# Gated cross-attention block with a routed mixture-of-experts feed-forward layer

A Trainium2 kernel in raw Bass, and a series of changes to it. Each change is traced through the code, then its result is given.

The first part runs over NG groups of 128 positions for all B batches: scores, masked softmax with its maximum, attention added into `x_all`, and second-norm statistics; each group's rows are then stored to `residual_rows` in DRAM. With B = 4, S = 1024, D = 256 and E = 8 there are NG = 8 groups, NT = 32 token tiles, ROW = 266 and COLS = 55. Vector builds one-hot tables in the bytes that `x_all` leaves free, and PE turns them into lists of tokens sorted by expert. The second part loops over the sorted tiles: Pool gathers rows, PE multiplies them by the expert's weights as high and low halves, Scalar and Vector apply the gate and the residual, and Pool scatters the result. Every order between engines and DMA queues is an explicit semaphore wait.

## The inputs

The reference program's inputs, by name, type and shape:

~~~text
x: float32 [4, 1024, 256]
ctx_1024: float32 [4, 77, 256]
fside_1xSxS2_0: float32 [1, 1024, 77]
g_xattn: float32 [1]
g_ffn: float32 [1]
L0_xattn_W1: float32 [256, 256]
L0_xattn_b1: float32 [256]
L0_xattn_W2: float32 [256, 256]
L0_xattn_b2: float32 [256]
L0_ffn_router_w: float32 [256, 8]
L0_ffn_router_b: float32 [8]
L0_ffn_w1: float32 [8, 256, 2048]
L0_ffn_w2: float32 [8, 1024, 256]
~~~

## The kernel

This version passes the check below. Parts that the changes do not touch are left out, as marked.

~~~python
from contextlib import ExitStack
import concourse.bass as bass
from concourse import mybir
FP32 = mybir.dt.float32
FP32R = mybir.dt.float32r
I32 = mybir.dt.int32
FP16 = mybir.dt.float16
ALU = mybir.AluOpType
ACT = mybir.ActivationFunctionType
AX = mybir.AxisListType
P = 128
def flamingo_block(nc, x, ctx_kv, mask, g_xattn, g_ffn, w1, b1, w2, b2, router_w, router_b, e_w1, e_w2, out):
    B, S, D = x.shape
    KEYS = ctx_kv.shape[1]
    E, _, F2 = e_w1.shape
    F = F2 // 2
    DC = D // P
    NG = S // P
    N = B * S
    NT = N // P
    KB = B * KEYS
    EPS = 1e-5
    SCALE = float(D) ** -0.5
    XW = D + E
    ROW = XW + 2
    KW = KEYS + E
    MIN_TILES = 3
    PIECES = 3
    PW = F2
    EW = PIECES * PW
    MAXT = NT + MIN_TILES * (E - 1)
    COLS = MAXT + 2
    HALF = 512
    HC = HALF // P
    HT = NT // 2
    FIRST = 3
    RES = 4
    RW = D + 1
    assert N <= 4096 and B % 2 == 0
    assert DC == 2 and F == 2 * HALF and (F // P) * D == PW and D * F2 == DC * P * PW
    x_groups = x.rearrange("b (s p) d -> s p b d", p=P)
    mask_groups = mask.rearrange("a (s p) k -> p (a s) k", p=P)
    out_rows = out.rearrange("b s d -> (b s) d")
    rows = nc.dram_tensor("residual_rows", (N, ROW), FP32).ap()
# ... lines 45 to 48 left out
    with ExitStack() as top:
        def buffers(stack, make):
            return lambda name, shape, dt=FP32: stack.enter_context(make(name, shape, dt))
        sb = buffers(top, nc.sbuf_tensor)
        def sem(name):
            return top.enter_context(nc.semaphore(name))
# ... lines 55 to 63 left out
        part1 = ExitStack()
        sb1 = buffers(part1, nc.sbuf_tensor)
        ps1 = buffers(part1, nc.psum_tensor)
        x_stack = ExitStack()
        x_all = buffers(x_stack, nc.sbuf_tensor)("x_all", [P, NG, B, ROW])
        x_stack.close()
        slot_iota = sb1("slot_iota", [P, P, NT], FP16)
        col_iota = sb1("col_iota", [P, COLS, NT], FP16)
        slot_hot = sb1("slot_hot", [P, P, NT], FP16)
        col_hot = sb1("col_hot", [P, COLS, NT], FP16)
        sb1("x_rest", [P, NG * B * ROW - NT * (P + COLS)])
        mask_in = sb1("mask_in", [P, NG, KEYS])
        mask_c = sb1("mask_c", [P, 2, B, KEYS])
        bias_c = sb1("bias_c", [P, KB])
        keys_t = sb1("keys_t", [P, DC, B, KW])
        values = sb1("values", [KEYS, B, XW])
        router_c = sb1("router_c", [P, DC, E])
        router_b_all = sb1("router_b_all", [P, E])
        bn1 = sb1("bn1", [P, NG, B, 6])
        mv1 = sb1("mv1", [P, NG, B, 2])
        rstd1 = sb1("rstd1", [P, NG, B])
        bn2 = sb1("bn2", [P, 2, B, 6])
        mv2 = sb1("mv2", [P, 2, B, 2])
        rstd2 = sb1("rstd2", [P, NG, B])
        var_eps1 = sb1("var_eps1", [P, NG, B])
        var_eps2 = sb1("var_eps2", [P, 2, B])
        minus_half = sb1("minus_half", [P, 3 * B])
        x_t = sb1("x_t", [P, 2, DC, B * P])
        masked = sb1("masked", [P, 2, B, KEYS])
        neg_max = sb1("neg_max", [P, 2, B])
        probs = sb1("probs", [P, 2, B, KEYS])
# ... lines 95 to 157 left out
        xt_lo = sb2("xt_lo", [P, DC, P], FP32R)
        silu = sb2("silu", [P, 2, HALF])
        hidden = sb2("hidden", [P, 2, HALF])
        ht_hi = sb2("ht_hi", [P, 2, HALF], FP32R)
        ht_lo = sb2("ht_lo", [P, 2, HALF], FP32R)
        out_tile = sb2("out_tile", [P, D])
        out_last = sb2("out_last", [P, D])
        pa = [ps2(f"pa{j}", [P, HALF]) for j in range(2)]
        pg = [ps2(f"pg{j}", [P, HALF]) for j in range(2)]
        ph = [ps2(f"ph{j}", [P, HALF]) for j in range(2)]
        py = ps2("py", [P, HALF])
        px = ps2("px", [P, HALF])
        part2.close()
# ... lines 171 to 173 left out
        b_loaded = sem("b_loaded")
        gates_loaded = sem("gates_loaded")
        router_loaded = sem("router_loaded")
        router_b_loaded = sem("router_b_loaded")
        mask_loaded = sem("mask_loaded")
        x_loaded = [sem(f"x_loaded{g}") for g in range(NG)]
        first_stored = sem("first_stored")
        rows_stored = sem("rows_stored")
        piece_loaded = sem("piece_loaded")
        consts_ready = sem("consts_ready")
        tanh_ready = sem("tanh_ready")
        w2t_psum = sem("w2t_psum")
        w2t_ready = sem("w2t_ready")
# ... lines 187 to 261 left out
        W_CHUNK = PW // 2
        EARLY = 5
        QUARTERS = 4
        QW = PW // QUARTERS
        N_CHUNK = PIECES * PW // W_CHUNK
        block = top.enter_context(nc.Block())
        @block.sync
        def _(sp):
            sp.dma_start(w2_in[:], w2.rearrange("(c p) d -> p c d", p=P)).then_inc(w2_loaded, 16)
            sp.dma_start(ctx_in[:], ctx_kv.rearrange("b k d -> k b d")).then_inc(ctx_loaded, 16)
            sp.dma_start(w1_in[:], w1.rearrange("(c p) d -> p c d", p=P)).then_inc(w1_loaded, 16)
            for g in range(NG):
                sp.dma_start(x_all[:, g, :, 0:D], x_groups[g]).then_inc(x_loaded[g], 16)
            for k in range(PIECES):
                if k:
                    sp.wait_ge(piece_loaded, 16 * k)
                at = staging[:, k * PW:(k + 1) * PW]
                if k < DC:
                    sp.dma_start(at, e_w1_pieces[k]).then_inc(piece_loaded, 16)
                else:
                    sp.dma_start(at.rearrange("p (c n) -> p c n", n=D), e_w2_pieces[0]).then_inc(piece_loaded, 16)
            for g in range(NG):
                sp.wait_ge(rstd2_ready, g + 1)
                sp.dma_start(rows_groups[g], x_all[:, g]).then_inc(first_stored if g < FIRST else rows_stored, 16)
            sp.wait_ge(first_stored, 16 * FIRST)
            sp.wait_ge(rows_stored, 16 * (NG - FIRST))
            sp.wait_ge(gate_ready, 1)
            with nc.allow_non_contiguous_dma(reason="one gate per row"):
                for b in range(B):
                    sp.dma_start(rows_gate[b], gate[:].rearrange("p (s b o) -> p s b o", b=B, o=1)[:, :, b]).then_inc(gate_stored, 16)
            for p in range(PIECES, E * PIECES):
                e, k = divmod(p, PIECES)
                sp.wait_ge(w_ready, p + 1 - PIECES)
                sp.wait_ge(piece_loaded, 16 * p)
                at = staging[:, k * PW:(k + 1) * PW]
                if k < DC:
                    sp.dma_start(at, e_w1_pieces[e * DC + k]).then_inc(piece_loaded, 16)
                else:
                    sp.dma_start(at.rearrange("p (c n) -> p c n", n=D), e_w2_pieces[e]).then_inc(piece_loaded, 16)
        @block.gpsimd
        def _(pool):
            step = [0]
            def link(instruction):
                step[0] += 1
                instruction.then_inc(pool_step, 1)
                pool.wait_ge(pool_step, step[0])
            link(nc.gpsimd.memset(ident[:], 0.0))
            nc.gpsimd.affine_select(out=ident[:], in_=ident[:], compare_op=ALU.not_equal, fill=1.0, base=0,
                                    pattern=[[-1, P]], channel_multiplier=1).then_inc(consts_ready, 1)
            nc.gpsimd.memset(mean_of[:], 1.0 / D)
            nc.gpsimd.memset(minus_half[:], -0.5).then_inc(consts_ready, 1)
# ... lines 313 to 321 left out
            for h in range(2):
                nc.gpsimd.iota(token_of[:, :, h * (B // 2):(h + 1) * (B // 2)], [[P, NG], [S, B // 2]],
                               base=h - (1 - h) * (N // 2), channel_multiplier=1,
                               allow_small_or_imprecise_dtypes=True).then_inc(consts_ready, 1)
            def norm1(first_group, end_group):
                n = (end_group - first_group) * B
                at = slice(first_group, end_group)
                pool.wait_ge(mv1_ready, end_group)
                link(nc.gpsimd.tensor_scalar(var_eps1[:, at], mv1[:, at, :, 1], EPS, None, ALU.add))
                nc.gpsimd.tensor_tensor(out=rstd1[:, at], in0=var_eps1[:, at],
                                        in1=minus_half[:, 0:n].rearrange("p (g b) -> p g b", b=B),
                                        op=ALU.pow).then_inc(rstd1_ready, end_group - first_group)
            def mask1(g):
                if g == 0:
                    pool.wait_ge(mask_loaded, 16)
                    pool.wait_ge(bias_ready, 1)
                if g >= 2:
                    pool.wait_ge(masked_ready, g - 1)
                nc.gpsimd.tensor_tensor(out=mask_c[:, g % 2], in0=bias_c[:].rearrange("p (b k) -> p b k", b=B),
                                        in1=mask_in[:, g:g + 1, :].to_broadcast([P, B, KEYS]),
                                        op=ALU.add).then_inc(mask_c_ready, 1)
            def norm2(g):
                r = g % 2
                pool.wait_ge(mv2_ready, g + 1)
                link(nc.gpsimd.tensor_scalar(var_eps2[:, r], mv2[:, r, :, 1], EPS, None, ALU.add))
                link(nc.gpsimd.tensor_tensor(out=rstd2[:, g], in0=var_eps2[:, r], in1=minus_half[:, 0:B], op=ALU.pow))
                nc.gpsimd.tensor_copy(x_all[:, g, :, XW + 1], rstd2[:, g])
                nc.gpsimd.tensor_tensor(out=x_all[:, g, :, XW], in0=mv2[:, r, :, 0], in1=rstd2[:, g],
                                        op=ALU.mult).then_inc(rstd2_ready, 1)
                link(nc.gpsimd.tensor_tensor(out=logit_tmp[:], in0=x_all[:, g, :, D:XW],
                                             in1=rstd2[:, g].unsqueeze(2).to_broadcast([P, B, E]), op=ALU.mult))
                if g == 0:
                    pool.wait_ge(router_b_loaded, 16)
                nc.gpsimd.tensor_tensor(out=logits[:, g * B:(g + 1) * B], in0=logit_tmp[:],
                                        in1=router_b_all[:].unsqueeze(1).to_broadcast([P, B, E]),
                                        op=ALU.add).then_inc(logits_ready, 1)
            def low0(c):
                pool.wait_ge(w_hi_ready, c + 1)
                at = slice(c * W_CHUNK, (c + 1) * W_CHUNK)
                lo = nc.gpsimd.tensor_tensor(out=w_lo[:, at], in0=staging[:, at], in1=w_hi[:, at].bitcast(FP32),
                                             op=ALU.subtract)
                if c % 2:
                    lo.then_inc(w_ready, 1)
            for g in range(EARLY - 1):
                norm1(g, g + 1)
# ... lines 367 to 369 left out
            for i in range(NG + 2):
                if 2 <= i + 1 < NG:
                    mask1(i + 1)
                if i < NG - EARLY:
                    norm1(EARLY + i, EARLY + i + 1)
                if 0 <= i - 2 < NG:
                    norm2(i - 2)
                if 0 <= i - 1 < N_CHUNK:
                    low0(i - 1)
                if i == NG - 1:
                    pool.wait_ge(first_stored, 16 * FIRST)
                    nc.gpsimd.iota(slot_iota[:], [[1, P], [0, NT]], base=0, channel_multiplier=0,
                                   allow_small_or_imprecise_dtypes=True)
                    nc.gpsimd.iota(col_iota[:], [[1, COLS], [0, NT]], base=0, channel_multiplier=0,
                                   allow_small_or_imprecise_dtypes=True).then_inc(iotas_ready, 1)
            def gather_rows(t, index):
                pool.indirect_dma_start(x_sorted[:], None, rows, bass.IndirectOffsetOnAxis(ap=index, axis=0),
                                        bounds_check=last_row(t), oob_is_err=False).then_inc(gathered, 16)
            def last_row(t):
                return N - 1 if isinstance(t, int) else pool.snap((t >> 6) + (N - 1))
            pool.wait_ge(gate_stored, 16 * B)
            pool.wait_ge(lists_ready, 1)
            for t in range(3):
                if t:
                    pool.wait_ge(xnorm_ready, t)
                    pool.wait_ge(res_ready, t)
                gather_rows(t, idx_gather[:, t:t + 1])
            pool.wait_ge(lists_ready, 3)
            pool.wait_ge(tables_ready, 1)
            last_tile = pool.value_load(last_sorted[:, 0:1], min_val=E * MIN_TILES - 1, max_val=MAXT - 1)
            total = pool.snap(last_tile + 1)
            def index_copies(t):
                pool.wait_ge(gathered, t * 16 + 32)
                if not (isinstance(t, int) and t == 1):
                    pool.wait_ge(scattered, t * 16 - 16)
                nc.gpsimd.tensor_copy(idx_now[:, 0:1], idx_gather[:, bass.ds(t + 2, 1)]).then_inc(idx_now_ready, 1)
                nc.gpsimd.tensor_copy(idx_now[:, 1:2], idx_scatter[:, bass.ds(t - 1, 1)]).then_inc(idx_now_ready, 1)
                pool.wait_ge(idx_now_ready, t * 2)
            def scatter(t, tile_rows):
                limit = last_row(t)
                pool.wait_ge(out_ready, t + 2)
                pool.indirect_dma_start(out_rows, bass.IndirectOffsetOnAxis(ap=idx_now[:, 1:2], axis=0), tile_rows[:],
                                        None, bounds_check=limit, oob_is_err=False).then_inc(scattered, 16)
            def low_part(t):
                piece = pool.value_load(tile_piece[:, bass.ds(t, 1)], min_val=0, max_val=E * PIECES - 1)
                with pool.If(piece > 0):
                    src = pool.snap((piece % PIECES) * PW)
                    dst = pool.snap(((piece // PIECES) & 1) * EW + src)
                    pool.wait_ge(w_hi_ready, piece + (N_CHUNK - PIECES + 1))
                    for q in range(QUARTERS):
                        lo = nc.gpsimd.tensor_tensor(out=w_lo[:, bass.ds(dst + q * QW, QW)],
                                                     in0=staging[:, bass.ds(src + q * QW, QW)],
                                                     in1=w_hi[:, bass.ds(dst + q * QW, QW)].bitcast(FP32),
                                                     op=ALU.subtract)
                    lo.then_inc(w_ready, 1)
            def tile(t):
                index_copies(t)
                pool.wait_ge(xnorm_ready, t + 2)
                pool.wait_ge(res_ready, t + 2)
                gather_rows(t + 2, idx_now[:, 0:1])
                scatter(t - 1, out_tile)
                low_part(t)
            low_part(0)
            tile(1)
            with pool.Fori(2, total) as t:
                tile(t)
            pool.wait_ge(scattered, last_tile * 16)
            nc.gpsimd.tensor_copy(idx_now[:, 1:2], idx_scatter[:, bass.ds(last_tile, 1)]).then_inc(idx_now_ready, 1)
            pool.wait_ge(idx_now_ready, last_tile * 2 + 1)
            scatter(last_tile, out_last)
            pool.wait_ge(gathered, total * 16 + 32)
            pool.wait_ge(scattered, total * 16)
        @block.scalar
        def _(act):
            with nc.allow_non_contiguous_dma(reason="small vectors"):
                act.dma_start(b1_in[:], b1.rearrange("(c p) -> p c", p=P)).then_inc(b_loaded, 16)
# ... lines 446 to 451 left out
            act.wait_ge(ctxt_psum, 1)
            nc.scalar.copy(ctx_t[:, 0], ps_s[0][:, 0:KB]).then_inc(ctxt_ready[0], 1)
            act.wait_ge(gates_loaded, 32)
            nc.scalar.activation(tanh_g[:], gates_in[:], ACT.Tanh).then_inc(tanh_ready, 1)
            act.wait_ge(m_psum, 1)
            nc.scalar.copy(m_t[:], ps_p[:].rearrange("p (c d) -> p c d", c=DC)).then_inc(mt_ready, 1)
            def copy_xt(g):
                act.wait_ge(xt1_psum, g + 1)
                if g >= 2:
                    act.wait_ge(scores_psum, g - 1)
                for k in range(DC):
                    last = nc.scalar.copy(x_t[:, g % 2, k], ps_xt[k][:])
                last.then_inc(xt1_ready, 1)
# ... lines 465 to 469 left out
            nc.scalar.mul(keys_t[:, 0, :, 0:KEYS], ps_p[:, 0:KB].rearrange("p (b k) -> p b k", b=B), SCALE
                          ).then_inc(keys_ready, 1)
            def high0(c):
                if c % 2 == 0:
                    act.wait_ge(piece_loaded, 16 * (c // 2 + 1))
                at = slice(c * W_CHUNK, (c + 1) * W_CHUNK)
                nc.scalar.copy(w_hi[:, at], staging[:, at]).then_inc(w_hi_ready, 1)
            def copy_pt(g):
                act.wait_ge(pt_psum, g + 1)
                if g >= 2:
                    act.wait_ge(attn_psum, B * (g - 1))
                nc.scalar.copy(probs_t[:, g % 2], ps_p[0:KEYS, :]).then_inc(pt_ready, 1)
            def softmax(g):
                r = g % 2
                act.wait_ge(max_ready, g + 1)
                if g >= 2:
                    act.wait_ge(pt_psum, g - 1)
                    act.wait_ge(inv_ready, g - 1)
                for b in range(B):
                    last = nc.scalar.activation(probs[:, r, b], masked[:, r, b], ACT.Exp, bias=neg_max[:, r, b:b + 1],
                                                accum_out=prob_sum[:, r, b:b + 1])
                last.then_inc(probs_ready, 1)
            for i in range(NG + 1):
                if i + 1 < NG:
                    copy_xt(i + 1)
                if 0 <= i - 1 < NG:
                    copy_pt(i - 1)
                if i < NG:
                    softmax(i)
                if i < N_CHUNK:
                    high0(i)
            act.wait_ge(centered, 1)
            nc.scalar.activation(work_e[:], work_b[:], ACT.Exp).then_inc(gate_exp, 1)
            act.wait_ge(tab_psum, 1)
            nc.scalar.copy(tables[:], ps_p[0:4, 0:P]).then_inc(tables_ready, 1)
            act.wait_ge(tables_ready, 1)
            last_tile = act.value_load(last_sorted[:, 0:1], min_val=E * MIN_TILES - 1, max_val=MAXT - 1)
            total = act.snap(last_tile + 1)
            def x_high(t):
                act.wait_ge(xt_psum, t + 1)
                nc.scalar.copy(xt_hi[:], px[:, 0:D].rearrange("p (k n) -> p k n", k=DC)).then_inc(xhi_ready, 1)
            def residual_copy(t):
                act.wait_ge(gathered, t * 16 + 16)
                act.wait_ge(gathered, t * 16 + 16)
                nc.scalar.copy(residual[:, bass.ds((t & (RES - 1)) * RW, RW)], x_sorted[:, 0:RW]).then_inc(res_ready, 1)
            def gate_half(t, j, start):
                act.wait_ge(up_psum[j], t + 1)
                if not start:
                    act.wait_ge(hidden_ready[j], t)
                nc.scalar.activation(silu[:, j], pa[j][:], ACT.Silu).then_inc(silu_ready[j], 1)
            def h_high(t, j, start):
                act.wait_ge(ht_psum[j], t + 1)
                if not start:
                    act.wait_ge(down_psum[j], t + j)
                nc.scalar.copy(ht_hi[:, j], ph[j][:]).then_inc(hhi_ready[j], 1)
            residual_copy(0)
            x_high(0)
            def tile(t, start):
                gate_half(t, 0, start)
                residual_copy(t + 1)
                act.wait_ge(up_psum[1], t + 1)
                x_high(t + 1)
                gate_half(t, 1, start)
                piece = act.value_load(tile_piece[:, bass.ds(t, 1)], min_val=0, max_val=E * PIECES - 1)
                first = act.value_load(tile_first[:, bass.ds(t, 1)], min_val=0, max_val=MAXT)
                h_high(t, 0, start)
                with act.If(piece > 0):
                    slot = ((piece // PIECES) & 1) * EW
                    src = (piece % PIECES) * PW
                    act.wait_ge(down_psum[1], first + 1)
                    act.wait_ge(piece_loaded, (piece + 1) * 16)
                    act.wait_ge(piece_loaded, (piece + 1) * 16)
                    nc.scalar.copy(w_hi[:, bass.ds(slot + src, PW)], staging[:, bass.ds(src, PW)]).then_inc(w_hi_ready, 1)
                h_high(t, 1, start)
# ... lines 544 to 547 left out
        def _(dve):
            def stats1(g):
                dve.wait_ge(x_loaded[g], 16)
                for b in range(B):
                    last = nc.vector.bn_stats(bn1[:, g, b], x_all[:, g, b, 0:D])
                last.then_inc(bn1_ready, 1)
                dve.wait_ge(bn1_ready, g + 1)
                for b in range(B):
                    last = nc.vector.bn_aggr(mv1[:, g, b], bn1[:, g, b])
                last.then_inc(mv1_ready, 1)
# ... lines 558 to 592 left out
            nc.vector.tensor_scalar(keys_t[:, 1, :, 0:KEYS], ps_o[1][:, 0:KB].rearrange("p (b k) -> p b k", b=B), SCALE,
                                    None, ALU.mult).then_inc(keys_ready, 1)
            dve.wait_ge(bias_psum, 1)
            nc.vector.tensor_scalar(bias_c[:], ps_s[1][:, 0:KB], SCALE, None, ALU.mult).then_inc(bias_ready, 1)
            stats1(4)
            def router_values():
                dve.wait_ge(vr_psum, 1)
                nc.vector.tensor_scalar(values[:, :, D:XW], ps_l[0:KEYS, 16:16 + B * E].rearrange("p (b e) -> p b e", b=B),
                                        tanh_g[0:KEYS, 0:1], None, ALU.mult).then_inc(vr_ready, 1)
            def mask_and_max(g):
                r = g % 2
                scored = ps_s[r][:, 0:B * KW].rearrange("p (b k) -> p b k", b=B)
                dve.wait_ge(scores_psum, g + 1)
                dve.wait_ge(mask_c_ready, g + 1)
                if g >= 2:
                    dve.wait_ge(probs_ready, g - 1)
                dve.wait_ge(rstd1_ready, g + 1)
                for b in range(B):
                    last = nc.vector.scalar_tensor_tensor(out=masked[:, r, b], in0=scored[:, b, 0:KEYS],
                                                          scalar=rstd1[:, g, b:b + 1], in1=mask_c[:, r, b],
                                                          op0=ALU.mult, op1=ALU.add)
                last.then_inc(masked_ready, 1)
                nc.vector.tensor_copy(x_all[:, g, :, D:XW], scored[:, :, KEYS:KW]).then_inc(x_logits_ready, 1)
                dve.wait_ge(masked_ready, g + 1)
                nc.vector.tensor_reduce(neg_max[:, r], masked[:, r], AX.X, ALU.max, negate=True).then_inc(max_ready, 1)
            def invert_sums(g):
                r = g % 2
                dve.wait_ge(probs_ready, g + 1)
                nc.vector.reciprocal(prob_inv[:, r], prob_sum[:, r]).then_inc(inv_ready, 1)
                dve.wait_ge(inv_ready, g + 1)
            def add_attention(g):
                r = g % 2
                dve.wait_ge(x_logits_ready, g + 1)
                for b in range(B):
                    dve.wait_ge(attn_psum, B * g + b + 1)
                    nc.vector.scalar_tensor_tensor(out=x_all[:, g, b, 0:XW], in0=ps_o[(B * g + b) % 3][:, 0:XW],
                                                   scalar=prob_inv[:, r, b:b + 1], in1=x_all[:, g, b, 0:XW],
                                                   op0=ALU.mult, op1=ALU.add).then_inc(x1_ready, 1)
            def stats2(g):
                r = g % 2
                dve.wait_ge(x1_ready, B * (g + 1))
                for b in range(B):
                    last = nc.vector.bn_stats(bn2[:, r, b], x_all[:, g, b, 0:D])
                last.then_inc(bn2_ready, 1)
                dve.wait_ge(bn2_ready, g + 1)
                if g >= 2:
                    dve.wait_ge(rstd2_ready, g - 1)
                for b in range(B):
                    last = nc.vector.bn_aggr(mv2[:, r, b], bn2[:, r, b])
                last.then_inc(mv2_ready, 1)
            for i in range(NG + 2):
                if i < NG:
                    mask_and_max(i)
                if 0 <= i - 2 < NG:
                    invert_sums(i - 2)
                    add_attention(i - 2)
# ... lines 649 to 654 left out
            def link(instruction):
                step[0] += 1
                instruction.then_inc(route_step, 1)
                dve.wait_ge(route_step, step[0])
            def over_experts(v):
                return v.unsqueeze(2).to_broadcast([P, NT, E])
            def over_tiles(v):
                return v.unsqueeze(1).to_broadcast([P, NT, E])
# ... lines 663 to 696 left out
                link(nc.vector.tensor_reduce(pos_i[:, 0], wa_et.rearrange("p e t -> p t e"), AX.X, ALU.add))
            nc.vector.tensor_scalar(pos_i[:, 1], pos_i[:, 0], 7, None, ALU.arith_shift_right)
            link(nc.vector.tensor_scalar(pos_i[:, 2], pos_i[:, 0], P - 1, None, ALU.bitwise_and))
            nc.vector.tensor_copy(pos_f[:], pos_i[:, 1:3]).then_inc(pos_ready, 1)
            dve.wait_ge(pos_ready, 1)
            dve.wait_ge(iotas_ready, 1)
            dve.wait_ge(first_stored, 16 * FIRST)
            dve.wait_ge(rows_stored, 16 * (NG - FIRST))
            for h in range(2):
                at = slice(h * HT, (h + 1) * HT)
                def of_token(v, n):
                    return v[:, at].unsqueeze(1).to_broadcast([P, n, HT])
                nc.vector.tensor_tensor(out=slot_hot[:, :, at], in0=slot_iota[:, :, at], in1=of_token(pos_f[:, 1], P),
                                        op=ALU.is_equal)
                link(nc.vector.tensor_tensor(out=col_hot[:, :, at], in0=col_iota[:, :, at],
                                             in1=of_token(pos_f[:, 0], COLS), op=ALU.is_equal))
                nc.vector.tensor_tensor(out=col_hot[:, :, at], in0=col_hot[:, :, at], in1=of_token(token_v, COLS),
                                        op=ALU.mult).then_inc(hot_ready, 1)
            dve.wait_ge(lists_step, 1)
            link(nc.vector.tensor_scalar(past_hole[:], ps_s[0][:, 0:COLS], 0.0, None, ALU.is_gt))
            nc.vector.scalar_tensor_tensor(out=idx_gather[:], in0=ps_s[0][:, 0:COLS], scalar=float(N // 2),
                                           in1=past_hole[:], op0=ALU.add, op1=ALU.subtract).then_inc(lists_ready, 1)
            nc.vector.tensor_scalar(empty[:], ps_s[0][:, 0:COLS], 0.0, float(N), ALU.is_equal, ALU.mult
                                    ).then_inc(lists_ready, 1)
            dve.wait_ge(lists_ready, 2)
            nc.vector.tensor_tensor(out=idx_scatter[:], in0=idx_gather[:], in1=empty[:], op=ALU.add).then_inc(lists_ready, 1)
            link(nc.vector.tensor_scalar(tab_w[:, 0], bounds[:, 0:E], part_iota[:], None, ALU.is_le))
            link(nc.vector.tensor_tensor(out=tab_w[:, 1], in0=tab_w[:, 0], in1=bounds[:, 0:E], op=ALU.mult))
# ... lines 725 to 733 left out
            nc.vector.scalar_tensor_tensor(out=tab[:, 2:3], in0=tab_k[:, 2:3], scalar=float(E * PIECES),
                                           in1=tab_k[:, 2:3], op0=ALU.is_lt, op1=ALU.mult).then_inc(tab_ready, 1)
            def norm(t):
                dve.wait_ge(gathered, t * 16 + 16)
                if not (isinstance(t, int) and t == 0):
                    dve.wait_ge(xt_psum, t)
                nc.vector.tensor_scalar(x_norm[:], x_sorted[:, 0:D], x_sorted[:, XW + 1:XW + 2], x_sorted[:, XW:XW + 1],
                                        ALU.mult, ALU.subtract).then_inc(xnorm_ready, 1)
            def x_low(t):
                dve.wait_ge(xhi_ready, t + 1)
                nc.vector.tensor_tensor(out=xt_lo[:], in0=px[:, 0:D].rearrange("p (k n) -> p k n", k=DC),
                                        in1=xt_hi[:].bitcast(FP32), op=ALU.subtract).then_inc(xlo_ready, 1)
            def multiply(t, j, start):
                dve.wait_ge(silu_ready[j], t + 1)
                if not start:
                    dve.wait_ge(ht_psum[j], t)
                nc.vector.tensor_tensor(out=hidden[:, j], in0=pg[j][:], in1=silu[:, j], op=ALU.mult
                                        ).then_inc(hidden_ready[j], 1)
            def h_low(t, j):
                dve.wait_ge(hhi_ready[j], t + 1)
                nc.vector.tensor_tensor(out=ht_lo[:, j], in0=ph[j][:], in1=ht_hi[:, j].bitcast(FP32),
                                        op=ALU.subtract).then_inc(hlo_ready[j], 1)
            def finish(t, tile_rows):
                if tile_rows is out_tile and not (isinstance(t, int) and t == 0):
                    dve.wait_ge(scattered, t * 16)
                dve.wait_ge(down_psum[1], t + 2)
                nc.vector.scalar_tensor_tensor(out=tile_rows[:], in0=py[:, 0:D], scalar=residual[:, bass.ds((t & (RES - 1)) * RW + D, 1)],
                                               in1=residual[:, bass.ds((t & (RES - 1)) * RW, D)], op0=ALU.mult,
                                               op1=ALU.add).then_inc(out_ready, 1)
            def tile(t, start):
                multiply(t, 0, start)
                norm(t + 1)
                x_low(t + 1)
                multiply(t, 1, start)
                h_low(t, 0)
                if not start:
                    finish(t - 1, out_tile)
                h_low(t, 1)
            dve.sem_inc(out_ready, 1)
            norm(0)
            x_low(0)
            tile(0, True)
            tile(1, False)
            dve.wait_ge(tables_ready, 1)
            last_tile = dve.value_load(last_sorted[:, 0:1], min_val=E * MIN_TILES - 1, max_val=MAXT - 1)
            total = dve.snap(last_tile + 1)
            with dve.Fori(2, total) as t:
                tile(t, False)
            finish(last_tile, out_last)
        @block.tensor
        def _(pe):
            mm = nc.tensor.matmul
            def transpose_tokens(g):
                pe.wait_ge(x_loaded[g], 16)
                if g:
                    pe.wait_ge(xt1_ready, g)
                for k in range(DC):
                    for b in range(B):
                        last = nc.tensor.transpose(ps_xt[k][:, b * P:(b + 1) * P], x_all[:, g, b, k * P:(k + 1) * P],
                                                   ident[:])
                last.then_inc(xt1_psum, 1)
# ... lines 795 to 853 left out
            def transpose_probs(g):
                pe.wait_ge(probs_ready, g + 1)
                if g:
                    pe.wait_ge(pt_ready, g)
                for b in range(B):
                    last = nc.tensor.transpose(ps_p[0:KEYS, b * P:(b + 1) * P], probs[:, g % 2, b], ident[:])
                last.then_inc(pt_psum, 1)
            def scores(g):
                pe.wait_ge(xt1_ready, g + 1)
                if g >= 2:
                    pe.wait_ge(max_ready, g - 1)
                    pe.wait_ge(x_logits_ready, g - 1)
                for b in range(B):
                    for k in range(DC):
                        last = mm(ps_s[g % 2][:, b * KW:(b + 1) * KW], x_t[:, g % 2, k, b * P:(b + 1) * P],
                                  keys_t[:, k, b], start=k == 0, stop=k == DC - 1)
                last.then_inc(scores_psum, 1)
            def attend(g):
                pe.wait_ge(pt_ready, g + 1)
                for b in range(B):
                    if B * g + b >= 3:
                        pe.wait_ge(x1_ready, B * g + b - 2)
                    mm(ps_o[(B * g + b) % 3][:, 0:XW], probs_t[:, g % 2, b * P:(b + 1) * P], values[:, b], start=True,
                       stop=True).then_inc(attn_psum, 1)
            def router_by_keys():
                for b in range(B):
                    for k in range(DC):
                        last = mm(ps_l[0:KEYS, 16 + b * E:16 + (b + 1) * E], ctx_t[:, k, b * KEYS:(b + 1) * KEYS],
                                  router_c[:, k], start=k == 0, stop=k == DC - 1)
                last.then_inc(vr_psum, 1)
# ... lines 884 to 899 left out
                    attend(i - 2)
            pe.wait_ge(onehot_ready, 1)
            pe.wait_ge(consts_ready, 4)
            hot = onehot[:].rearrange("p e t -> p (e t)")
            mm(ps_xt[1][:, 0:E * NT], ones[:], hot, start=True, stop=True)
            mm(ps_xt[0][:, 0:E * NT], not_before[:], hot, start=True, stop=True).then_inc(ranks_psum, 1)
            for t in range(NT):
                if t % HT == 0:
                    pe.wait_ge(hot_ready, t // HT + 1)
                last = mm(ps_s[0][:, 0:COLS], slot_hot[:, :, t], col_hot[:, :, t], start=t == 0, stop=t == NT - 1)
            last.then_inc(lists_step, 1)
            pe.wait_ge(tab_ready, 1)
            nc.tensor.transpose(ps_p[0:4, 0:P], tab[:], ident[:]).then_inc(tab_psum, 1)
            def transpose_x(t):
                pe.wait_ge(xnorm_ready, t + 1)
                for k in range(DC):
                    last = nc.tensor.transpose(px[:, k * P:(k + 1) * P], x_norm[:, k * P:(k + 1) * P], ident[:])
                last.then_inc(xt_psum, 1)
            def up(t, j, slot):
                if j == 0:
                    pe.wait_ge(xhi_ready, t + 1)
                n = 0
                for xt, ws in ((xt_hi, (w_hi, w_lo)), (xt_lo, (w_hi,))):
                    if j == 0 and xt is xt_lo:
                        pe.wait_ge(xlo_ready, t + 1)
                    for k in range(DC):
                        for w in ws:
                            for ps, col in ((pa[j], j * HALF), (pg[j], F + j * HALF)):
                                last = mm(ps[:], xt[:, k], w[:, bass.ds(slot + (k * PW + col), HALF)], start=n == 0,
                                          stop=n == 3 * DC - 1)
                            n += 1
                last.then_inc(up_psum[j], 1)
            def transpose_h(t, j, start=False):
                pe.wait_ge(hidden_ready[j], t + 1)
                if j == 0 and not start:
                    pe.wait_ge(hlo_ready[0], t)
                for c in range(HC):
                    last = nc.tensor.transpose(ph[j][:, c * P:(c + 1) * P], hidden[:, j, c * P:(c + 1) * P], ident[:])
                last.then_inc(ht_psum[j], 1)
            def down(t, j, slot):
                n = 0
                for c in range(HC):
                    for ht, ws in ((ht_hi, (w_hi, w_lo)), (ht_lo, (w_hi,))):
                        for w in ws:
                            last = mm(py[:, 0:D], ht[:, j, c * P:(c + 1) * P],
                                      w[:, bass.ds(slot + (DC * PW + (j * HC + c) * D), D)],
                                      start=j == 0 and n == 0, stop=j == 1 and n == 3 * HC - 1)
                            n += 1
                last.then_inc(down_psum[j], 1)
            pe.sem_inc(down_psum[1], 1)
            transpose_x(0)
            pe.wait_ge(w_ready, PIECES)
            pe.wait_ge(lists_ready, 2)
            up(0, 0, 0)
            up(0, 1, 0)
            transpose_x(1)
            pe.wait_ge(tables_ready, 1)
            last_tile = pe.value_load(last_sorted[:, 0:1], min_val=E * MIN_TILES - 1, max_val=MAXT - 1)
# ... lines 958 to 963 left out
            with pe.Fori(1, total) as t:
                now = pe.snap(expert_now)
                old = pe.snap(expert_old)
                pe.wait_ge(w_ready, now * PIECES + DC)
                up(t, 0, (now & 1) * EW)
                transpose_h(t - 1, 1)
# ... lines 970 to 988 left out
_INS = ['x', 'ctx_1024', 'fside_1xSxS2_0', 'g_xattn', 'g_ffn', 'L0_xattn_W1', 'L0_xattn_b1', 'L0_xattn_W2',
        'L0_xattn_b2', 'L0_ffn_router_w', 'L0_ffn_router_b', 'L0_ffn_w1', 'L0_ffn_w2']
def kernel(**inputs):
# ... lines 992 to 996 left out
    for name in _INS:
        a = np.ascontiguousarray(inputs[name])
        arrays[f"in_{name}"] = a
        args.append(nc.dram_tensor(f"in_{name}", a.shape, mybir.dt.from_np(a.dtype), kind="ExternalInput").ap())
    x = inputs["x"]
    args.append(nc.dram_tensor("out_0", x.shape, mybir.dt.from_np(np.dtype("float32")), kind="ExternalOutput").ap())
# ... lines 1003 to 1006 left out
~~~

## The check

Each version is built for the chip and then run in the instruction-level simulator with its race detector on. The run must end, and the outputs must be finite and agree with the reference within bounds. A version can fail by a data race (a PSUM bank conflict among them), a semaphore race, a deadlock, NaN or inf, wrong values, a read of memory that it has not written, or a refusal by the build. The simulator fills memory that was never written with NaN and refuses most reads of bytes that still belong to an earlier tile.

## Change 1, to the kernel above

~~~diff
--- before.py
+++ after.py
@@ -33,7 +33,6 @@
     HALF = 512
     HC = HALF // P
     HT = NT // 2
-    FIRST = 3
     RES = 4
     RW = D + 1
     assert N <= 4096 and B % 2 == 0
@@ -161,7 +160,6 @@
         ht_hi = sb2("ht_hi", [P, 2, HALF], FP32R)
         ht_lo = sb2("ht_lo", [P, 2, HALF], FP32R)
         out_tile = sb2("out_tile", [P, D])
-        out_last = sb2("out_last", [P, D])
         pa = [ps2(f"pa{j}", [P, HALF]) for j in range(2)]
         pg = [ps2(f"pg{j}", [P, HALF]) for j in range(2)]
         ph = [ps2(f"ph{j}", [P, HALF]) for j in range(2)]
@@ -177,7 +175,6 @@
         router_b_loaded = sem("router_b_loaded")
         mask_loaded = sem("mask_loaded")
         x_loaded = [sem(f"x_loaded{g}") for g in range(NG)]
-        first_stored = sem("first_stored")
         rows_stored = sem("rows_stored")
         piece_loaded = sem("piece_loaded")
         consts_ready = sem("consts_ready")
@@ -282,9 +279,8 @@
                     sp.dma_start(at.rearrange("p (c n) -> p c n", n=D), e_w2_pieces[0]).then_inc(piece_loaded, 16)
             for g in range(NG):
                 sp.wait_ge(rstd2_ready, g + 1)
-                sp.dma_start(rows_groups[g], x_all[:, g]).then_inc(first_stored if g < FIRST else rows_stored, 16)
-            sp.wait_ge(first_stored, 16 * FIRST)
-            sp.wait_ge(rows_stored, 16 * (NG - FIRST))
+                sp.dma_start(rows_groups[g], x_all[:, g]).then_inc(rows_stored, 16)
+            sp.wait_ge(rows_stored, 16 * NG)
             sp.wait_ge(gate_ready, 1)
             with nc.allow_non_contiguous_dma(reason="one gate per row"):
                 for b in range(B):
@@ -377,7 +373,7 @@
                 if 0 <= i - 1 < N_CHUNK:
                     low0(i - 1)
                 if i == NG - 1:
-                    pool.wait_ge(first_stored, 16 * FIRST)
+                    pool.wait_ge(rows_stored, 16 * 3)
                     nc.gpsimd.iota(slot_iota[:], [[1, P], [0, NT]], base=0, channel_multiplier=0,
                                    allow_small_or_imprecise_dtypes=True)
                     nc.gpsimd.iota(col_iota[:], [[1, COLS], [0, NT]], base=0, channel_multiplier=0,
@@ -405,11 +401,10 @@
                 nc.gpsimd.tensor_copy(idx_now[:, 0:1], idx_gather[:, bass.ds(t + 2, 1)]).then_inc(idx_now_ready, 1)
                 nc.gpsimd.tensor_copy(idx_now[:, 1:2], idx_scatter[:, bass.ds(t - 1, 1)]).then_inc(idx_now_ready, 1)
                 pool.wait_ge(idx_now_ready, t * 2)
-            def scatter(t, tile_rows):
-                limit = last_row(t)
+            def scatter(t):
                 pool.wait_ge(out_ready, t + 2)
-                pool.indirect_dma_start(out_rows, bass.IndirectOffsetOnAxis(ap=idx_now[:, 1:2], axis=0), tile_rows[:],
-                                        None, bounds_check=limit, oob_is_err=False).then_inc(scattered, 16)
+                pool.indirect_dma_start(out_rows, bass.IndirectOffsetOnAxis(ap=idx_now[:, 1:2], axis=0), out_tile[:],
+                                        None, bounds_check=last_row(t), oob_is_err=False).then_inc(scattered, 16)
             def low_part(t):
                 piece = pool.value_load(tile_piece[:, bass.ds(t, 1)], min_val=0, max_val=E * PIECES - 1)
                 with pool.If(piece > 0):
@@ -427,7 +422,7 @@
                 pool.wait_ge(xnorm_ready, t + 2)
                 pool.wait_ge(res_ready, t + 2)
                 gather_rows(t + 2, idx_now[:, 0:1])
-                scatter(t - 1, out_tile)
+                scatter(t - 1)
                 low_part(t)
             low_part(0)
             tile(1)
@@ -436,7 +431,7 @@
             pool.wait_ge(scattered, last_tile * 16)
             nc.gpsimd.tensor_copy(idx_now[:, 1:2], idx_scatter[:, bass.ds(last_tile, 1)]).then_inc(idx_now_ready, 1)
             pool.wait_ge(idx_now_ready, last_tile * 2 + 1)
-            scatter(last_tile, out_last)
+            scatter(last_tile)
             pool.wait_ge(gathered, total * 16 + 32)
             pool.wait_ge(scattered, total * 16)
         @block.scalar
@@ -700,8 +695,6 @@
             nc.vector.tensor_copy(pos_f[:], pos_i[:, 1:3]).then_inc(pos_ready, 1)
             dve.wait_ge(pos_ready, 1)
             dve.wait_ge(iotas_ready, 1)
-            dve.wait_ge(first_stored, 16 * FIRST)
-            dve.wait_ge(rows_stored, 16 * (NG - FIRST))
             for h in range(2):
                 at = slice(h * HT, (h + 1) * HT)
                 def of_token(v, n):
@@ -753,11 +746,11 @@
                 dve.wait_ge(hhi_ready[j], t + 1)
                 nc.vector.tensor_tensor(out=ht_lo[:, j], in0=ph[j][:], in1=ht_hi[:, j].bitcast(FP32),
                                         op=ALU.subtract).then_inc(hlo_ready[j], 1)
-            def finish(t, tile_rows):
-                if tile_rows is out_tile and not (isinstance(t, int) and t == 0):
+            def finish(t):
+                if not (isinstance(t, int) and t == 0):
                     dve.wait_ge(scattered, t * 16)
                 dve.wait_ge(down_psum[1], t + 2)
-                nc.vector.scalar_tensor_tensor(out=tile_rows[:], in0=py[:, 0:D], scalar=residual[:, bass.ds((t & (RES - 1)) * RW + D, 1)],
+                nc.vector.scalar_tensor_tensor(out=out_tile[:], in0=py[:, 0:D], scalar=residual[:, bass.ds((t & (RES - 1)) * RW + D, 1)],
                                                in1=residual[:, bass.ds((t & (RES - 1)) * RW, D)], op0=ALU.mult,
                                                op1=ALU.add).then_inc(out_ready, 1)
             def tile(t, start):
@@ -767,7 +760,7 @@
                 multiply(t, 1, start)
                 h_low(t, 0)
                 if not start:
-                    finish(t - 1, out_tile)
+                    finish(t - 1)
                 h_low(t, 1)
             dve.sem_inc(out_ready, 1)
             norm(0)
@@ -779,7 +772,7 @@
             total = dve.snap(last_tile + 1)
             with dve.Fori(2, total) as t:
                 tile(t, False)
-            finish(last_tile, out_last)
+            finish(last_tile)
         @block.tensor
         def _(pe):
             mm = nc.tensor.matmul
@@ -917,12 +910,10 @@
                 last.then_inc(xt_psum, 1)
             def up(t, j, slot):
                 if j == 0:
-                    pe.wait_ge(xhi_ready, t + 1)
+                    pe.wait_ge(xlo_ready, t + 1)
                 n = 0
-                for xt, ws in ((xt_hi, (w_hi, w_lo)), (xt_lo, (w_hi,))):
-                    if j == 0 and xt is xt_lo:
-                        pe.wait_ge(xlo_ready, t + 1)
-                    for k in range(DC):
+                for k in range(DC):
+                    for xt, ws in ((xt_hi, (w_hi, w_lo)), (xt_lo, (w_hi,))):
                         for w in ws:
                             for ps, col in ((pa[j], j * HALF), (pg[j], F + j * HALF)):
                                 last = mm(ps[:], xt[:, k], w[:, bass.ds(slot + (k * PW + col), HALF)], start=n == 0,
~~~

The change folds `first_stored` into `rows_stored`, drops the Vector engine's waits on the row stores, uses `out_tile` for the last tile, and reorders `up` behind `xlo_ready`. Two things are to be checked: whether `rows_stored` at `16 * 3` means the first three stores have finished reading `x_all`, and whether every store has read the bytes under `slot_hot` and `col_hot` before they are written.

The sync queue issues `sp.dma_start(rows_groups[g], x_all[:, g]).then_inc(rows_stored, 16)` for all eight groups, each held by `sp.wait_ge(rstd2_ready, g + 1)` and not by the store before it. Pool raises `rstd2_ready` in `norm2`, and in the pass with `i == NG - 1` it has issued `norm2(0)` to `norm2(5)` ahead of `pool.wait_ge(rows_stored, 16 * 3)`. Six stores may then be in flight on one semaphore. The Trainium skill's page "DMA: Bandwidth & Descriptors" states that each engine of a DMA posts its own increment, and that a later DMA's increments can fill an earlier one's count. Eight engines through six stores and eight through none make 48, with group 0 still partly unread. The wait does not single out the first three stores.

`slot_hot` and `col_hot` span bytes 11712 to 23424 of a partition; a group takes 4256, so they cover groups 2 to 5. Vector's loop now stands behind `pos_ready` and `iotas_ready`, a second fault. The Pool wait is met first, since `iotas_ready` is raised after it.

Verdict: it fails with a semaphore race.

Result: the version failed with a semaphore race.

~~~text
SemaphoreRace: Pool (I-296) waits for semaphore $116 rows_stored >= 48, which can be met by SP (I-69) (incremented it to 16), SP (I-71) (incremented it to 32), SP (I-73) (incremented it to 48) and also by SP (I-75) (incremented it to 64), SP (I-77) (incremented it to 80), SP (I-79) (incremented it to 96): on hardware the wait may pass after either.
~~~

## Change 2, to the kernel above

~~~diff
--- before.py
+++ after.py
@@ -161,7 +161,6 @@
         ht_hi = sb2("ht_hi", [P, 2, HALF], FP32R)
         ht_lo = sb2("ht_lo", [P, 2, HALF], FP32R)
         out_tile = sb2("out_tile", [P, D])
-        out_last = sb2("out_last", [P, D])
         pa = [ps2(f"pa{j}", [P, HALF]) for j in range(2)]
         pg = [ps2(f"pg{j}", [P, HALF]) for j in range(2)]
         ph = [ps2(f"ph{j}", [P, HALF]) for j in range(2)]
@@ -405,11 +404,10 @@
                 nc.gpsimd.tensor_copy(idx_now[:, 0:1], idx_gather[:, bass.ds(t + 2, 1)]).then_inc(idx_now_ready, 1)
                 nc.gpsimd.tensor_copy(idx_now[:, 1:2], idx_scatter[:, bass.ds(t - 1, 1)]).then_inc(idx_now_ready, 1)
                 pool.wait_ge(idx_now_ready, t * 2)
-            def scatter(t, tile_rows):
-                limit = last_row(t)
+            def scatter(t):
                 pool.wait_ge(out_ready, t + 2)
-                pool.indirect_dma_start(out_rows, bass.IndirectOffsetOnAxis(ap=idx_now[:, 1:2], axis=0), tile_rows[:],
-                                        None, bounds_check=limit, oob_is_err=False).then_inc(scattered, 16)
+                pool.indirect_dma_start(out_rows, bass.IndirectOffsetOnAxis(ap=idx_now[:, 1:2], axis=0), out_tile[:],
+                                        None, bounds_check=last_row(t), oob_is_err=False).then_inc(scattered, 16)
             def low_part(t):
                 piece = pool.value_load(tile_piece[:, bass.ds(t, 1)], min_val=0, max_val=E * PIECES - 1)
                 with pool.If(piece > 0):
@@ -427,7 +425,7 @@
                 pool.wait_ge(xnorm_ready, t + 2)
                 pool.wait_ge(res_ready, t + 2)
                 gather_rows(t + 2, idx_now[:, 0:1])
-                scatter(t - 1, out_tile)
+                scatter(t - 1)
                 low_part(t)
             low_part(0)
             tile(1)
@@ -436,7 +434,7 @@
             pool.wait_ge(scattered, last_tile * 16)
             nc.gpsimd.tensor_copy(idx_now[:, 1:2], idx_scatter[:, bass.ds(last_tile, 1)]).then_inc(idx_now_ready, 1)
             pool.wait_ge(idx_now_ready, last_tile * 2 + 1)
-            scatter(last_tile, out_last)
+            scatter(last_tile)
             pool.wait_ge(gathered, total * 16 + 32)
             pool.wait_ge(scattered, total * 16)
         @block.scalar
@@ -753,11 +751,11 @@
                 dve.wait_ge(hhi_ready[j], t + 1)
                 nc.vector.tensor_tensor(out=ht_lo[:, j], in0=ph[j][:], in1=ht_hi[:, j].bitcast(FP32),
                                         op=ALU.subtract).then_inc(hlo_ready[j], 1)
-            def finish(t, tile_rows):
-                if tile_rows is out_tile and not (isinstance(t, int) and t == 0):
+            def finish(t):
+                if not (isinstance(t, int) and t == 0):
                     dve.wait_ge(scattered, t * 16)
                 dve.wait_ge(down_psum[1], t + 2)
-                nc.vector.scalar_tensor_tensor(out=tile_rows[:], in0=py[:, 0:D], scalar=residual[:, bass.ds((t & (RES - 1)) * RW + D, 1)],
+                nc.vector.scalar_tensor_tensor(out=out_tile[:], in0=py[:, 0:D], scalar=residual[:, bass.ds((t & (RES - 1)) * RW + D, 1)],
                                                in1=residual[:, bass.ds((t & (RES - 1)) * RW, D)], op0=ALU.mult,
                                                op1=ALU.add).then_inc(out_ready, 1)
             def tile(t, start):
@@ -767,7 +765,7 @@
                 multiply(t, 1, start)
                 h_low(t, 0)
                 if not start:
-                    finish(t - 1, out_tile)
+                    finish(t - 1)
                 h_low(t, 1)
             dve.sem_inc(out_ready, 1)
             norm(0)
@@ -779,7 +777,7 @@
             total = dve.snap(last_tile + 1)
             with dve.Fori(2, total) as t:
                 tile(t, False)
-            finish(last_tile, out_last)
+            finish(last_tile)
         @block.tensor
         def _(pe):
             mm = nc.tensor.matmul
@@ -917,12 +915,10 @@
                 last.then_inc(xt_psum, 1)
             def up(t, j, slot):
                 if j == 0:
-                    pe.wait_ge(xhi_ready, t + 1)
+                    pe.wait_ge(xlo_ready, t + 1)
                 n = 0
-                for xt, ws in ((xt_hi, (w_hi, w_lo)), (xt_lo, (w_hi,))):
-                    if j == 0 and xt is xt_lo:
-                        pe.wait_ge(xlo_ready, t + 1)
-                    for k in range(DC):
+                for k in range(DC):
+                    for xt, ws in ((xt_hi, (w_hi, w_lo)), (xt_lo, (w_hi,))):
                         for w in ws:
                             for ps, col in ((pa[j], j * HALF), (pg[j], F + j * HALF)):
                                 last = mm(ps[:], xt[:, k], w[:, bass.ds(slot + (k * PW + col), HALF)], start=n == 0,
~~~

The change removes `out_last` so that the last tile also goes through `out_tile`, and makes `up` wait once on `xlo_ready` and loop over `k` outermost. Two things are to be checked: whether `finish(last_tile)` writes `out_tile` only after the preceding scatter has read it, and whether the single `xlo_ready` wait in `up` covers every read of `xt_hi` and `xt_lo`.

`scatter(t)` waits for `out_ready` at t + 2. Vector gives one increment by `dve.sem_inc(out_ready, 1)` and one per `finish`, so t + 2 is reached only by `finish(t)`. Before `finish(t)` writes, only scatters 0 to t - 1 can have been issued, and together they add t * 16. `dve.wait_ge(scattered, t * 16)` is therefore a full count. `last_tile` is not an int, so `finish(last_tile)` keeps this wait, and every earlier scatter has read `out_tile` before the last result lands in it.

`x_low(t)` waits for `xhi_ready` at t + 1, and its subtract alone raises `xlo_ready`, so `xlo_ready` at t + 1 covers both `xt_hi` and `xt_lo`. The wait stands ahead of every matmul of the `j == 0` call; the `j == 1` call follows on PE. `x_high(t + 1)` refills `xt_hi` only after `act.wait_ge(up_psum[1], t + 1)`, and `x_low(t + 1)` after that copy. With `k` outermost `n` still runs 0 to 5 for `pa[j]` and `pg[j]`, so `start` and `stop` fall on the first and sixth matmul of each.

Verdict: it passes the check.

Result: the version passed the check.

## Change 3, on top of change 2

~~~diff
--- before.py
+++ after.py
@@ -698,8 +698,6 @@
             nc.vector.tensor_copy(pos_f[:], pos_i[:, 1:3]).then_inc(pos_ready, 1)
             dve.wait_ge(pos_ready, 1)
             dve.wait_ge(iotas_ready, 1)
-            dve.wait_ge(first_stored, 16 * FIRST)
-            dve.wait_ge(rows_stored, 16 * (NG - FIRST))
             for h in range(2):
                 at = slice(h * HT, (h + 1) * HT)
                 def of_token(v, n):
~~~

The change deletes the Vector engine's waits on `first_stored` and `rows_stored` ahead of the one-hot loop. Two things are to be checked: whether `iotas_ready` is raised only after the stores have read the `x_all` bytes under `slot_iota` and `col_iota`, and whether every store that reads `x_all` bytes under `slot_hot` and `col_hot` is ordered before the writes to them.

Pool raises `iotas_ready` on the second iota, behind `pool.wait_ge(first_stored, 16 * FIRST)`. Three stores, of groups 0 to 2, increment `first_stored`, so 48 is its full count. A group takes 4 * 266 * 4 = 4256 bytes of a partition. The two iota tables take 2 * 32 * (128 + 55) = 11712 bytes, less than the 12768 of three groups, so they replace only rows that have been stored.

`slot_hot` follows at 11712 and ends at 19904; `col_hot` ends at 23424. They lie over groups 2 to 5, and the stores of groups 3, 4 and 5 increment `rows_stored`. `sp.wait_ge(rstd2_ready, g + 1)` lets such a store start and shows nothing of its end. The waits that stand directly ahead of the loop are now `pos_ready`, which Vector raises itself, and `iotas_ready`, which reflects groups 0 to 2. The first `tensor_tensor` of the loop writes all 128 slots of `slot_hot`, across groups 2 to 4, so it can overwrite rows of group 3 that the DMA has yet to read.

Verdict: it fails with a data race.

Result: the version failed with a data race.

~~~text
RaceCondition: Single-core race (core 0)
WRITE(slot_hot) without proper synchronization with prior op READ(x_all) that updates rows_stored to 16, but this WRITE only waited on rows_stored >= 0. The prior op is SDMA packets on HWDGE queue of SP (qSPDynamicHW) engines 0,1,2,3,4,5,6,7,8,9,10,11,12,13,14,15 (#17 on engine 0).
Prior Instruction I-75 :  SP DMACopy wait:S[rstd2_ready]>=4 out=[dt.float32@residual_rows_set+102144:[[266, 128], [272384, 4], [1, 266]]] in=[dt.float32@x_all_set+3192:[[8512, 128], [266, 4], [1, 266]]] queue=qSPDynamicHW mode=Copy oob_is_err=True cce_op=AluOpType.bypass single_packet=False ant_dge_precooked=True  update:S[rows_stored]+=16
[cut]
~~~

## Change 4, on top of change 2

~~~diff
--- before.py
+++ after.py
@@ -915,10 +915,12 @@
                 last.then_inc(xt_psum, 1)
             def up(t, j, slot):
                 if j == 0:
-                    pe.wait_ge(xlo_ready, t + 1)
+                    pe.wait_ge(xhi_ready, t + 1)
                 n = 0
-                for k in range(DC):
-                    for xt, ws in ((xt_hi, (w_hi, w_lo)), (xt_lo, (w_hi,))):
+                for xt, ws in ((xt_hi, (w_hi, w_lo)), (xt_lo, (w_hi,))):
+                    if j == 0 and xt is xt_lo:
+                        pe.wait_ge(xlo_ready, t + 1)
+                    for k in range(DC):
                         for w in ws:
                             for ps, col in ((pa[j], j * HALF), (pg[j], F + j * HALF)):
                                 last = mm(ps[:], xt[:, k], w[:, bass.ds(slot + (k * PW + col), HALF)], start=n == 0,
~~~

The change makes `up` run all `xt_hi` products first behind `xhi_ready`, and wait on `xlo_ready` only before the `xt_lo` products. Two things are to be checked: whether every read of `xt_lo`, in both halves `j`, follows the `xlo_ready` wait for its tile, and whether `start` and `stop` still fall on the first and last matmul into each of `pa[j]` and `pg[j]`.

In `up` the line `pe.wait_ge(xlo_ready, t + 1)` runs when the outer loop reaches `xt_lo`, after the `xt_hi` matmuls and before the first matmul that reads `xt_lo`. `xt_hi` itself is covered by `xhi_ready`, which the copy in `x_high(t)` raises. A call with `j == 1` reads both on the same PE queue behind the `j == 0` call, which has passed both waits. `x_high(t + 1)` refills `xt_hi` only after `act.wait_ge(up_psum[1], t + 1)`, raised on the last matmul of the `j == 1` call, and `x_low(t + 1)` waits for that copy.

`n` advances once per pair of matmuls, one into `pa[j]` and one into `pg[j]`. `xt_hi` gives 2 * 2 steps, n = 0 to 3, and `xt_lo` gives 2 * 1, n = 4 and 5. `start` falls at 0 and `stop` at 3 * DC - 1 = 5, in both tensors. Each is [P, 512] in fp32, 2 KiB per partition; the Trainium skill's page "PSUM — Partial Sum Buffer" limits what a first matmul clears to its own 2 KiB bank, so the two sums do not disturb each other.

Verdict: it passes the check.

Result: the version passed the check.

## Change 5, to the kernel above

~~~diff
--- before.py
+++ after.py
@@ -32,8 +32,8 @@
     COLS = MAXT + 2
     HALF = 512
     HC = HALF // P
-    HT = NT // 2
-    FIRST = 3
+    ROUNDS = ((0, 3), (3, 6), (6, NG))
+    FIRST = 4
     RES = 4
     RW = D + 1
     assert N <= 4096 and B % 2 == 0
@@ -67,11 +67,11 @@
         x_stack = ExitStack()
         x_all = buffers(x_stack, nc.sbuf_tensor)("x_all", [P, NG, B, ROW])
         x_stack.close()
-        slot_iota = sb1("slot_iota", [P, P, NT], FP16)
-        col_iota = sb1("col_iota", [P, COLS, NT], FP16)
-        slot_hot = sb1("slot_hot", [P, P, NT], FP16)
-        col_hot = sb1("col_hot", [P, COLS, NT], FP16)
-        sb1("x_rest", [P, NG * B * ROW - NT * (P + COLS)])
+        slot_hot = sb1("slot_hot", [P, NG, P, B], FP16)
+        col_hot = sb1("col_hot", [P, NG, COLS, B], FP16)
+        slot_iota = sb1("slot_iota", [P, P, B], FP16)
+        col_iota = sb1("col_iota", [P, COLS, B], FP16)
+        sb1("x_rest", [P, NG * B * ROW - (NT + B) * (P + COLS) // 2])
         mask_in = sb1("mask_in", [P, NG, KEYS])
         mask_c = sb1("mask_c", [P, 2, B, KEYS])
         bias_c = sb1("bias_c", [P, KB])
@@ -378,9 +378,9 @@
                     low0(i - 1)
                 if i == NG - 1:
                     pool.wait_ge(first_stored, 16 * FIRST)
-                    nc.gpsimd.iota(slot_iota[:], [[1, P], [0, NT]], base=0, channel_multiplier=0,
+                    nc.gpsimd.iota(slot_iota[:], [[1, P], [0, B]], base=0, channel_multiplier=0,
                                    allow_small_or_imprecise_dtypes=True)
-                    nc.gpsimd.iota(col_iota[:], [[1, COLS], [0, NT]], base=0, channel_multiplier=0,
+                    nc.gpsimd.iota(col_iota[:], [[1, COLS], [0, B]], base=0, channel_multiplier=0,
                                    allow_small_or_imprecise_dtypes=True).then_inc(iotas_ready, 1)
             def gather_rows(t, index):
                 pool.indirect_dma_start(x_sorted[:], None, rows, bass.IndirectOffsetOnAxis(ap=index, axis=0),
@@ -701,16 +701,18 @@
             dve.wait_ge(pos_ready, 1)
             dve.wait_ge(iotas_ready, 1)
             dve.wait_ge(first_stored, 16 * FIRST)
-            dve.wait_ge(rows_stored, 16 * (NG - FIRST))
-            for h in range(2):
-                at = slice(h * HT, (h + 1) * HT)
-                def of_token(v, n):
-                    return v[:, at].unsqueeze(1).to_broadcast([P, n, HT])
-                nc.vector.tensor_tensor(out=slot_hot[:, :, at], in0=slot_iota[:, :, at], in1=of_token(pos_f[:, 1], P),
+            for first_group, end_group in ROUNDS:
+                at = slice(first_group, end_group)
+                n = end_group - first_group
+                def of_group(table, m):
+                    return table[:].unsqueeze(1).to_broadcast([P, n, m, B])
+                def of_token(v, m):
+                    return v.rearrange("p (g b) -> p g b", b=B)[:, at].unsqueeze(2).to_broadcast([P, n, m, B])
+                nc.vector.tensor_tensor(out=slot_hot[:, at], in0=of_group(slot_iota, P), in1=of_token(pos_f[:, 1], P),
                                         op=ALU.is_equal)
-                link(nc.vector.tensor_tensor(out=col_hot[:, :, at], in0=col_iota[:, :, at],
+                link(nc.vector.tensor_tensor(out=col_hot[:, at], in0=of_group(col_iota, COLS),
                                              in1=of_token(pos_f[:, 0], COLS), op=ALU.is_equal))
-                nc.vector.tensor_tensor(out=col_hot[:, :, at], in0=col_hot[:, :, at], in1=of_token(token_v, COLS),
+                nc.vector.tensor_tensor(out=col_hot[:, at], in0=col_hot[:, at], in1=of_token(token_v[:], COLS),
                                         op=ALU.mult).then_inc(hot_ready, 1)
             dve.wait_ge(lists_step, 1)
             link(nc.vector.tensor_scalar(past_hole[:], ps_s[0][:, 0:COLS], 0.0, None, ALU.is_gt))
@@ -903,10 +905,12 @@
             hot = onehot[:].rearrange("p e t -> p (e t)")
             mm(ps_xt[1][:, 0:E * NT], ones[:], hot, start=True, stop=True)
             mm(ps_xt[0][:, 0:E * NT], not_before[:], hot, start=True, stop=True).then_inc(ranks_psum, 1)
-            for t in range(NT):
-                if t % HT == 0:
-                    pe.wait_ge(hot_ready, t // HT + 1)
-                last = mm(ps_s[0][:, 0:COLS], slot_hot[:, :, t], col_hot[:, :, t], start=t == 0, stop=t == NT - 1)
+            for r, (first_group, end_group) in enumerate(ROUNDS):
+                pe.wait_ge(hot_ready, r + 1)
+                for g in range(first_group, end_group):
+                    for b in range(B):
+                        last = mm(ps_s[0][:, 0:COLS], slot_hot[:, g, :, b], col_hot[:, g, :, b],
+                                  start=g == 0 and b == 0, stop=g == NG - 1 and b == B - 1)
             last.then_inc(lists_step, 1)
             pe.wait_ge(tab_ready, 1)
             nc.tensor.transpose(ps_p[0:4, 0:P], tab[:], ident[:]).then_inc(tab_psum, 1)
~~~

The change lays the one-hot tables out by group, shrinks the iotas, builds the tables in three rounds, sets `FIRST` to 4 and drops the Vector engine's `rows_stored` wait. Two things are to be checked: whether all four tables lie within the `x_all` groups that `first_stored` covers, and whether `slot_hot` and `col_hot` keep each token's index through the rounds that `hot_ready` counts.

`slot_hot` now comes first with 2 * 32 * 128 = 8192 bytes of a partition, then `col_hot` with 3520, `slot_iota` with 1024 and `col_iota` with 440, 13176 in all. A group of `x_all` takes 4256 bytes, so the tables end inside group 3, below 17024. The stores of groups 0 to 3 raise `first_stored` by 16 each, so `16 * FIRST` = 64 is its full count. Pool waits for it before the iotas and Vector before the loop. By then Pool has issued `norm2(5)`, so all four stores can start. Groups 4 to 7, counted on `rows_stored`, share no byte with a table.

On a partition the tokens are indexed g * B + b, as in `logits[:, g * B:(g + 1) * B]`, and `"p (g b) -> p g b"` splits the index that way. PE pairs `slot_hot[:, g, :, b]` with `col_hot[:, g, :, b]`, the same token in both. Each round raises `hot_ready` once, on its last write, and PE waits for r + 1 before that round's groups. The 3 + 3 + 2 groups give 32 matmuls, with `start` on the first and `stop` on the last.

Verdict: it passes the check.

Result: the version passed the check.

## Change 6, on top of change 5

~~~diff
--- before.py
+++ after.py
@@ -34,6 +34,7 @@
     HC = HALF // P
     ROUNDS = ((0, 3), (3, 6), (6, NG))
     FIRST = 4
+    JOINED = NG - 2
     RES = 4
     RW = D + 1
     assert N <= 4096 and B % 2 == 0
@@ -374,14 +375,16 @@
                     norm1(EARLY + i, EARLY + i + 1)
                 if 0 <= i - 2 < NG:
                     norm2(i - 2)
-                if 0 <= i - 1 < N_CHUNK:
-                    low0(i - 1)
+                if 0 <= i - (NG - 1) < 2:
+                    low0(i - (NG - 1))
                 if i == NG - 1:
                     pool.wait_ge(first_stored, 16 * FIRST)
                     nc.gpsimd.iota(slot_iota[:], [[1, P], [0, B]], base=0, channel_multiplier=0,
                                    allow_small_or_imprecise_dtypes=True)
                     nc.gpsimd.iota(col_iota[:], [[1, COLS], [0, B]], base=0, channel_multiplier=0,
                                    allow_small_or_imprecise_dtypes=True).then_inc(iotas_ready, 1)
+            for c in range(2, 2 * DC):
+                low0(c)
             def gather_rows(t, index):
                 pool.indirect_dma_start(x_sorted[:], None, rows, bass.IndirectOffsetOnAxis(ap=index, axis=0),
                                         bounds_check=last_row(t), oob_is_err=False).then_inc(gathered, 16)
@@ -394,6 +397,9 @@
                     pool.wait_ge(xnorm_ready, t)
                     pool.wait_ge(res_ready, t)
                 gather_rows(t, idx_gather[:, t:t + 1])
+                if t == 0:
+                    for c in range(2 * DC, N_CHUNK):
+                        low0(c)
             pool.wait_ge(lists_ready, 3)
             pool.wait_ge(tables_ready, 1)
             last_tile = pool.value_load(last_sorted[:, 0:1], min_val=E * MIN_TILES - 1, max_val=MAXT - 1)
@@ -479,6 +485,10 @@
                 if g >= 2:
                     act.wait_ge(attn_psum, B * (g - 1))
                 nc.scalar.copy(probs_t[:, g % 2], ps_p[0:KEYS, :]).then_inc(pt_ready, 1)
+            def copy_logits(g):
+                act.wait_ge(masked_ready, g + 1)
+                scored = ps_s[g % 2][:, 0:B * KW].rearrange("p (b k) -> p b k", b=B)
+                nc.scalar.copy(x_all[:, g, :, D:XW], scored[:, :, KEYS:KW]).then_inc(x_logits_ready, 1)
             def softmax(g):
                 r = g % 2
                 act.wait_ge(max_ready, g + 1)
@@ -495,9 +505,10 @@
                 if 0 <= i - 1 < NG:
                     copy_pt(i - 1)
                 if i < NG:
+                    copy_logits(i)
                     softmax(i)
-                if i < N_CHUNK:
-                    high0(i)
+            for c in range(N_CHUNK):
+                high0(c)
             act.wait_ge(centered, 1)
             nc.scalar.activation(work_e[:], work_b[:], ACT.Exp).then_inc(gate_exp, 1)
             act.wait_ge(tab_psum, 1)
@@ -612,7 +623,6 @@
                                                           scalar=rstd1[:, g, b:b + 1], in1=mask_c[:, r, b],
                                                           op0=ALU.mult, op1=ALU.add)
                 last.then_inc(masked_ready, 1)
-                nc.vector.tensor_copy(x_all[:, g, :, D:XW], scored[:, :, KEYS:KW]).then_inc(x_logits_ready, 1)
                 dve.wait_ge(masked_ready, g + 1)
                 nc.vector.tensor_reduce(neg_max[:, r], masked[:, r], AX.X, ALU.max, negate=True).then_inc(max_ready, 1)
             def invert_sums(g):
@@ -631,15 +641,18 @@
             def stats2(g):
                 r = g % 2
                 dve.wait_ge(x1_ready, B * (g + 1))
+                if 2 <= g < JOINED + 2:
+                    dve.wait_ge(rstd2_ready, g - 1)
                 for b in range(B):
                     last = nc.vector.bn_stats(bn2[:, r, b], x_all[:, g, b, 0:D])
-                last.then_inc(bn2_ready, 1)
-                dve.wait_ge(bn2_ready, g + 1)
-                if g >= 2:
-                    dve.wait_ge(rstd2_ready, g - 1)
-                for b in range(B):
-                    last = nc.vector.bn_aggr(mv2[:, r, b], bn2[:, r, b])
-                last.then_inc(mv2_ready, 1)
+                if g < JOINED:
+                    last.then_inc(mv2_ready, 1)
+                else:
+                    last.then_inc(bn2_ready, 1)
+                    dve.wait_ge(bn2_ready, g - JOINED + 1)
+                    for b in range(B):
+                        last = nc.vector.bn_aggr(mv2[:, r, b], bn2[:, r, b])
+                    last.then_inc(mv2_ready, 1)
             for i in range(NG + 2):
                 if i < NG:
                     mask_and_max(i)
@@ -952,7 +965,7 @@
                 last.then_inc(down_psum[j], 1)
             pe.sem_inc(down_psum[1], 1)
             transpose_x(0)
-            pe.wait_ge(w_ready, PIECES)
+            pe.wait_ge(w_ready, DC)
             pe.wait_ge(lists_ready, 2)
             up(0, 0, 0)
             up(0, 1, 0)
~~~

The change moves the logits copy to the Scalar engine, runs `high0` and `low0` later, limits `bn_aggr` in `stats2` to groups from `JOINED` on, and lowers the first `w_ready` wait to `DC`. Two things are to be checked: whether `mv2` holds each group's mean and variance when `norm2` reads it, and whether the third weight piece is complete before the first `down` reads it.

`JOINED` is NG - 2 = 6. In `stats2` a group below 6 now puts `last.then_inc(mv2_ready, 1)` on its last `bn_stats`, which writes `bn2`. The line `last = nc.vector.bn_aggr(mv2[:, r, b], bn2[:, r, b])` stands in the `else`, for groups 6 and 7. `norm2` is unchanged: it waits for `mv2_ready` at g + 1, then takes `mv2[:, r, :, 1]` as the variance and `mv2[:, r, :, 0]` as the mean. For g = 0 the statistics of group 0 bring the count to 1, and Pool goes on to compute `var_eps2[:, r]` with r = 0. Row 0 of `mv2` is first filled by the `bn_aggr` of group 6, behind the wait for `rstd2_ready` at 5, so `norm2(0)` reads words that have not been written.

The third weight piece is chunks 4 and 5, and `low0(5)` raises `w_ready` to 3. `up(0, 0, 0)` reads only the first DC = 2 pieces. Pool issues these two chunks after the first gather, behind every `norm2` on its queue, so the read of `mv2` is met first.

Verdict: it reads memory that it has not written, or goes out of bounds.

Result: the version read memory that it had not written, or went out of bounds.

~~~text
RuntimeError: Attempt to read data for sbuf tensor mv2 (id: 31) accessed memory that's uninitialized
~~~
